# End of the batch pipeline: two of the second-to-last batch's feed-forward tiles deferred past the unit loop, and the last batch's attention output read directly from PSUM

A Trainium2 kernel in raw Bass, reviewed for correctness before it was run.

## The reference

~~~python
import numpy as np
import jax
import jax.numpy as jnp
def _softmax(x, axis=-1):
    return jax.nn.softmax(x, axis=axis)
def _gelu(x):
    return jax.nn.gelu(x, approximate=True)
def _silu(x):
    return jax.nn.silu(x)
def _sigmoid(x):
    return jax.nn.sigmoid(x)
def _layernorm(x, axis=-1, eps=1e-05):
    m = jnp.mean(x, axis=axis, keepdims=True)
    v = jnp.var(x, axis=axis, keepdims=True)
    return (x - m) / jnp.sqrt(v + eps)
def _scatter_add(tgt, idx, src, axis=0):
    return tgt.at[idx].add(src)
def _segment_sum(src, seg, n):
    return jax.ops.segment_sum(src, seg, n)
kernel_name = 'mk_flamingo_gated_d1_seqx_r2_28b499'
def setup_inputs(seed: int=0):
    np.random.seed(seed)
    _w = jnp.asarray
    def _rec_inputs():
        import jax
        import jax.numpy as jnp
        _rk = jax.random.key(seed)
        x = -0.0002928 + 1 * jax.random.normal(jax.random.fold_in(_rk, 1), (8, 512, 512), jnp.float32)
        _lenS = 512 - jax.random.randint(jax.random.fold_in(_rk, 7), (8,), 0, max(1, 512 // 4) + 1, jnp.int32)
        _lenS2 = 77 - jax.random.randint(jax.random.fold_in(_rk, 8), (8,), 0, max(1, 77 // 4) + 1, jnp.int32)
        _ctx_768P = jax.random.normal(jax.random.fold_in(_rk, 11), (8, 16, 384), jnp.float32)
        _ctx_768c = jax.random.dirichlet(jax.random.fold_in(_rk, 511), 0.3 * jnp.ones((16,), jnp.float32), (8, 77))
        _ctx_768t = jnp.einsum('bsk,bkd->bsd', _ctx_768c, _ctx_768P)
        _ctx_768t = _ctx_768t * jax.lax.rsqrt(jnp.mean(jnp.square(_ctx_768t)) + 1e-12) * 0.953939
        ctx_768 = 2.09791e-05 + 1.00001 * (_ctx_768t + 0.3 * jax.random.normal(jax.random.fold_in(_rk, 611), (8, 77, 384), jnp.float32))
        _validS = jnp.arange(512)[None, :] < _lenS[:, None]
        _validS2 = jnp.arange(77)[None, :] < _lenS2[:, None]
        _causal = jnp.tril(jnp.ones((512, 512), dtype=bool))
        mask_BxS2_bf1 = jnp.ones((8, 77), dtype=bool)
        _g = jax.random.normal(jax.random.fold_in(_rk, 9001), (2, 1), jnp.float32)
        _g = jnp.sign(_g) * jnp.maximum(jnp.abs(_g), 1.0) + (_g == 0) * 1.0
        g_xattn = _g[0]
        g_ffn = _g[1]
        return (x, ctx_768, mask_BxS2_bf1, g_xattn, g_ffn)
    x, ctx_768, mask_BxS2_bf1, g_xattn, g_ffn = _rec_inputs()
    def _L0_xattn_setup():
        import jax, jax.numpy as jnp
        import numpy as np
        import math
        B, N, M = (4, 512, 512)
        DIM, CTX_DIM = (512, 384)
        HEADS, DIM_HEAD = (16, 64)
        INNER = HEADS * DIM_HEAD
        def layer_norm(t, g, eps=1e-05):
            mean = jnp.mean(t, axis=-1, keepdims=True)
            var = jnp.mean((t - mean) ** 2, axis=-1, keepdims=True)
            return (t - mean) * jax.lax.rsqrt(var + eps) * g
        key = jax.random.key(seed)
        ks = jax.random.split(key, 8)
        return {'x': jax.random.normal(ks[0], (B, N, DIM), jnp.float32), 'context': jax.random.normal(ks[1], (B, M, CTX_DIM), jnp.float32), 'mask': jnp.ones((B, M), dtype=bool), 'g_norm': jnp.ones((DIM,), jnp.float32), 'null_kv': jax.random.normal(ks[2], (2, DIM_HEAD), jnp.float32), 'Wq': jax.random.normal(ks[3], (DIM, INNER), jnp.float32) * DIM ** (-0.5), 'Wkv': jax.random.normal(ks[4], (CTX_DIM, 2 * INNER), jnp.float32) * CTX_DIM ** (-0.5), 'Wout': jax.random.normal(ks[5], (INNER, DIM), jnp.float32) * INNER ** (-0.5), 'g_out': jnp.ones((DIM,), jnp.float32)}
    _L0_xattn_all = _L0_xattn_setup()
    _L0_xattn_in = {k: v for k, v in _L0_xattn_all.items() if k in ('g_norm', 'null_kv', 'Wq', 'Wkv', 'Wout', 'g_out')}
    del _L0_xattn_all
    def _L0_ffn_setup():
        import jax, jax.numpy as jnp
        import numpy as np
        NUM_OPS, B, T, D = (8, 8, 256, 512)
        key = jax.random.key(seed)
        k1, k2, k3, k4 = jax.random.split(key, 4)
        x = jax.random.normal(k1, (B, T, D), dtype=jnp.float32)
        W = jax.random.normal(k2, (NUM_OPS, D, D), dtype=jnp.float32) * 0.02
        b = jnp.zeros((NUM_OPS, D), dtype=jnp.float32)
        logits = 0.001 * jax.random.normal(k3, (NUM_OPS,), dtype=jnp.float32)
        u = jax.random.uniform(k4, (NUM_OPS,), dtype=jnp.float32, minval=1e-06, maxval=1.0 - 1e-06)
        return {'x': x, 'W': W, 'b': b, 'logits': logits, 'u': u}
    _L0_ffn_all = _L0_ffn_setup()
    _L0_ffn_in = {k: v for k, v in _L0_ffn_all.items() if k in ('W', 'b', 'logits', 'u')}
    del _L0_ffn_all
    return {'x': x, 'ctx_768': ctx_768, 'mask_BxS2_bf1': mask_BxS2_bf1, 'g_xattn': g_xattn, 'g_ffn': g_ffn, 'L0_xattn_g_norm': _L0_xattn_in['g_norm'], 'L0_xattn_null_kv': _L0_xattn_in['null_kv'], 'L0_xattn_Wq': _L0_xattn_in['Wq'], 'L0_xattn_Wkv': _L0_xattn_in['Wkv'], 'L0_xattn_Wout': _L0_xattn_in['Wout'], 'L0_xattn_g_out': _L0_xattn_in['g_out'], 'L0_ffn_W': _L0_ffn_in['W'], 'L0_ffn_b': _L0_ffn_in['b'], 'L0_ffn_logits': _L0_ffn_in['logits'], 'L0_ffn_u': _L0_ffn_in['u']}
def reference(x, ctx_768, mask_BxS2_bf1, g_xattn, g_ffn, L0_xattn_g_norm, L0_xattn_null_kv, L0_xattn_Wq, L0_xattn_Wkv, L0_xattn_Wout, L0_xattn_g_out, L0_ffn_W, L0_ffn_b, L0_ffn_logits, L0_ffn_u):
    import jax
    import jax.numpy as jnp
    def _L0_xattn_ref(x, context, mask, g_norm, null_kv, Wq, Wkv, Wout, g_out):
        import jax, jax.numpy as jnp
        import numpy as np
        import math
        B, N, M = (4, 512, 512)
        DIM, CTX_DIM = (512, 384)
        HEADS, DIM_HEAD = (16, 64)
        INNER = HEADS * DIM_HEAD
        def layer_norm(t, g, eps=1e-05):
            mean = jnp.mean(t, axis=-1, keepdims=True)
            var = jnp.mean((t - mean) ** 2, axis=-1, keepdims=True)
            return (t - mean) * jax.lax.rsqrt(var + eps) * g
        b = x.shape[0]
        scale = DIM_HEAD ** (-0.5)
        sqrt_scale = math.sqrt(scale)
        x = layer_norm(x, g_norm)
        q = x @ Wq
        kv = context @ Wkv
        k, v = jnp.split(kv, 2, axis=-1)
        def to_heads(t):
            return t.reshape(b, t.shape[1], HEADS, DIM_HEAD).transpose(0, 2, 1, 3)
        q, k, v = (to_heads(q), to_heads(k), to_heads(v))
        nk = jnp.broadcast_to(null_kv[0], (b, HEADS, 1, DIM_HEAD))
        nv = jnp.broadcast_to(null_kv[1], (b, HEADS, 1, DIM_HEAD))
        k = jnp.concatenate([nk, k], axis=2)
        v = jnp.concatenate([nv, v], axis=2)
        q = q * sqrt_scale
        k = k * sqrt_scale
        sim = jnp.einsum('bhid,bhjd->bhij', q, k)
        max_neg = -jnp.finfo(sim.dtype).max
        full_mask = jnp.pad(mask, ((0, 0), (1, 0)), constant_values=True)
        sim = jnp.where(full_mask[:, None, None, :], sim, max_neg)
        attn = jax.nn.softmax(sim.astype(jnp.float32), axis=-1).astype(sim.dtype)
        out = jnp.einsum('bhij,bhjd->bhid', attn, v)
        out = out.transpose(0, 2, 1, 3).reshape(b, -1, INNER)
        out = out @ Wout
        return layer_norm(out, g_out)
    def _L0_ffn_ref(x, W, b, logits, u):
        import jax, jax.numpy as jnp
        import numpy as np
        NUM_OPS, B, T, D = (8, 8, 256, 512)
        gumbel = -jnp.log(-jnp.log(u))
        idx = jnp.argmax(jax.nn.log_softmax(logits) + gumbel)
        out = jnp.einsum('btd,de->bte', x, W[idx]) + b[idx]
        return out
    x = x + jnp.tanh(g_xattn[0]) * _L0_xattn_ref(_layernorm(x, axis=-1), ctx_768, mask_BxS2_bf1, L0_xattn_g_norm, L0_xattn_null_kv, L0_xattn_Wq, L0_xattn_Wkv, L0_xattn_Wout, L0_xattn_g_out)
    x = x + jnp.tanh(g_ffn[0]) * _L0_ffn_ref(_layernorm(x, axis=-1), L0_ffn_W, L0_ffn_b, L0_ffn_logits, L0_ffn_u)
    return x
_drawn_inputs = setup_inputs
def setup_inputs(seed=0):
    import zlib
    import numpy as np
    out = dict(_drawn_inputs(seed))
    spreads = {'L0_xattn_g_norm': (1.0, 0.2), 'L0_xattn_g_out': (1.0, 0.2), 'L0_ffn_b': (0.0, 0.1)}
    factors = {}
    for name, (base, spread) in spreads.items():
        noise = np.random.default_rng([zlib.crc32(name.encode()), seed]).standard_normal(out[name].shape)
        drawn = base * np.exp(spread * noise) if base else spread * noise
        out[name] = jnp.asarray(drawn.astype(out[name].dtype))
    for name, factor in factors.items():
        out[name] = (out[name] * factor).astype(out[name].dtype)
    return out
~~~

## The kernel before

This version passed the check below.

Parts that the change does not touch are left out, as marked.

~~~python
from contextlib import ExitStack
import concourse.bass as bass
from concourse import mybir
F32 = mybir.dt.float32
F32R = mybir.dt.float32r
U32 = mybir.dt.uint32
U8 = mybir.dt.uint8
ALU = mybir.AluOpType
ACT = mybir.ActivationFunctionType
AX = mybir.AxisListType
P = 128
EPS = 1e-5
MASKED = 3.0e38
DH = 64
def flamingo_program(nc, x, ctx_t, mask, g_xattn, g_ffn, g_norm, null_kv, w_q, w_kv, w_out, g_out,
                     ffn_w, ffn_b, ffn_logits, ffn_u, out):
    B, N, D = x.shape
    C, BJ = ctx_t.shape
    J = BJ // B
    JN = J + 1
    INNER = w_q.shape[1]
    E = ffn_w.shape[0]
    TT = N // P
    DC = D // P
    CC = C // P
    NU = INNER // P
    HALF = NU // 2
    W2 = 2 * JN
    JH = BJ // 2
    KB = 6
    VT = (BJ + P - 1) // P
# ... lines 32 to 35 left out
    def sb(name, shape, dt=F32):
        return stack.enter_context(nc.sbuf_tensor(name, shape, dt))
    def sem(name):
        return stack.enter_context(nc.semaphore(name))
    k_dram = nc.dram_tensor("k_dram", (INNER, BJ), F32, kind="Internal").ap()
    v_dram = nc.dram_tensor("v_dram", (BJ, INNER), F32, kind="Internal").ap()
    with stack:
        ps = stack.enter_context(nc.psum_tensor("ps", [P, 8, 512], F32))
        SCORE, WORK = 4, 5
# ... lines 45 to 81 left out
        with early:
            def esb(name, shape, dt=F32):
                return early.enter_context(nc.sbuf_tensor(name, shape, dt))
# ... lines 85 to 159 left out
        s_xt_hi = sem("s_xt_hi")
        s_y = sem("s_y")
        s_zn = sem("s_zn")
        s_zt_hi = sem("s_zt_hi")
# ... lines 164 to 173 left out
        s_x_var = sem("s_x_var")
        s_y_bn = sem("s_y_bn")
        s_y_mv = sem("s_y_mv")
        s_y_var = sem("s_y_var")
        s_yg = sem("s_yg")
        s_x1 = sem("s_x1")
        s_z_bn = sem("s_z_bn")
# ... lines 181 to 183 left out
        s_zt_lo = sem("s_zt_lo")
        s_res = sem("s_res")
        s_sub = sem("s_sub")
        s_prob = sem("s_prob")
# ... lines 188 to 195 left out
        W_K, W_V, W_Q, W_O = 0, CC, 2 * CC, 2 * CC + DC
        W_F = W_O + NU // 2
        W_END = W_F + DC // 2
        def stage_of(n):
            s = stage[:, n % 3, :]
            return s if n < W_O else s.rearrange("p (a d) -> p a d", a=2)
        def parts_of(n):
            if n < W_V:
                return wk_hi[:, n, :], wk_lo[:, n, :], None
            if n < W_Q:
                return wv_hi[:, n - W_V, :], wv_lo[:, n - W_V, :], None
            if n < W_O:
                c = n - W_Q
                return wq_hi[:, c, :], wq_lo[:, c, :], gn[:, c:c + 1]
            if n < W_F:
                c = 2 * (n - W_O)
                return wo_hi[:, c:c + 2, :], wo_lo[:, c:c + 2, :], None
            c = 2 * (n - W_F)
            return wf_hi[:, c:c + 2, :], wf_lo[:, c:c + 2, :], tanh_g[:, 1:2]
        EARLY_V = 2
        KEY_SPLITS = {7: CC + 2, 9: W_Q, 11: W_Q + 1, 12: W_Q + 2, 15: W_Q + 3}
        def value_rows(n):
            return n // 2, min(P, BJ - n // 2 * P)
        def when(engine, semaphore, count):
            if not isinstance(count, int) or count > 0:
                engine.wait_ge(semaphore, count)
        def splits_in(b, u):
            if isinstance(b, int) and b == 0:
                return {1: [W_O], 2: [W_O + 1], 4: [W_O + 2], 5: [W_O + 3], 6: [W_F], 7: [W_F + 1]}.get(u, [])
            return []
        def run(engine, slot):
            for u in range(NU):
                slot(0, u)
            with engine.Fori(1, B - 1) as b:
# ... lines 230 to 235 left out
        def has(b):
            if isinstance(b, int):
                return b < B, b + 1 < B, 0 < b < B
            return True, True, True
        def unit_back(b, u, lag):
            there = not isinstance(b, int) or 0 <= NU * b + u - lag < NU * B
            return there, (u - lag) % NU
        X_STATS_A, X_STATS_B = {0: [0], 1: [2]}, {0: [1], 1: [3]}
        X_NORM_A, X_NORM_B = {1: [0], 2: [2, 3]}, {1: [1]}
        X_TURN_5, X_TURN_7 = {1: [0], 3: [3]}, {1: [1], 2: [2]}
        ring = [("v", 0), ("x", 0), ("x", 1), ("v", 1), ("x", 2), ("x", 3), ("v", 2), ("v", 3)]
        V_LATE = {0: (4, 5), 1: (6, 7), 2: (8, 9)}
        assert 2 * VT == 10 and TT == 4
        psum_scores = ps[:, SCORE, 0:2 * W2].rearrange("p (g j) -> p g j", j=JN)
        block = stack.enter_context(nc.Block())
        @block.sync
        def _(sp):
# ... lines 253 to 262 left out
            def load_x(b, t):
                sp.dma_start(xin[:, t, :], x_tok[bass.ds(b * N + t * P, P), :]).then_inc(s_x_in[t], 16)
            for c in range(CC):
                sp.dma_start(ctx_in[:, c, :], ctx_t[c * P:(c + 1) * P, :]).then_inc(s_ctx_in[c], 16)
# ... lines 267 to 292 left out
            for i in range(KB):
                sp.wait_ge(s_k_out[i], 32 if i + KB < NU else 16)
            load_keys(0, 1)
            sp.wait_ge(s_v_out[0], 16)
# ... lines 297 to 314 left out
            def batch(b):
                cur, nxt, _ = has(b)
                prev = not (isinstance(b, int) and b == 0)
                if cur and prev:
                    when(sp, s_pv_mm, NU * b)
                    load_values(b, 1)
                if nxt:
                    for h in range(2):
                        when(sp, s_k_lo[h], 2 * (b + 1))
                        load_keys(b + 1, h)
                    if not (isinstance(b, int) and b + 2 >= B):
                        for t in range(TT):
                            when(sp, s_xt_mm, TT * (b + 1) + t + 1)
                            load_x(b + 2, t)
                    when(sp, s_pv_mm, NU * b + HALF)
                    load_values(b + 1, 0)
                if prev:
                    for t in range(TT):
                        when(sp, s_res, TT * (b - 1) + t + 1)
                        sp.dma_start(out_tok[bass.ds((b - 1) * N + t * P, P), :], row[:, t, :])\
                            .then_inc(s_out, 16)
                if cur:
                    if prev:
                        when(sp, s_out, 16 * TT * b)
                    sp.dma_start(x_res[:], x_tok[bass.ds(b * N, N), :].rearrange("(t p) d -> p t d", p=P))\
                        .then_inc(s_res_in, 16)
            batch(0)
            with sp.Fori(1, B - 2) as b:
                batch(b)
            batch(B - 2)
            batch(B - 1)
            batch(B)
            sp.wait_ge(s_out, 16 * TT * B)
        @block.tensor
        def _(pe):
            def three(out_ap, terms, first, last):
                mm = None
                for n, (a_hi, a_lo, b_hi, b_lo) in enumerate(terms):
                    pe.matmul(out_ap, a_hi, b_hi, start=(first and n == 0), stop=False)
                    pe.matmul(out_ap, a_lo, b_hi, start=False, stop=False)
                    mm = pe.matmul(out_ap, a_hi, b_lo, start=False, stop=(last and n == len(terms) - 1))
                return mm
            def turn_x(b, t, bank):
                pe.wait_ge(s_ident, 2)
                when(pe, s_xn, TT * b + t + 1)
                for c in range(DC):
                    mm = pe.transpose(ps[:, bank, c * P:(c + 1) * P], xin[:, t, c * P:(c + 1) * P], ident[:])
                mm.then_inc(s_xt_mm, 1)
            def keys(j, chunks_of_k):
                c, h = j // 2, j % 2
                cols, toks = slice(c * P, (c + 1) * P), slice(h * JH, (h + 1) * JH)
                return three(ps[:, (j + 2) % 8, 0:JH],
                             [(wk_hi[:, k, cols], wk_lo[:, k, cols], ctx_hi[:, k, toks], ctx_lo[:, k, toks])
                              for k in chunks_of_k], chunks_of_k[0] == 0, chunks_of_k[-1] == CC - 1)
            def values(n, bank):
                m, rows = value_rows(n)
                toks, cols = slice(m * P, m * P + rows), slice(n % 2 * 512, (n % 2 + 1) * 512)
                three(ps[0:rows, bank, :],
                      [(ctx_hi[:, k, toks], ctx_lo[:, k, toks], wv_hi[:, k, cols], wv_lo[:, k, cols])
                       for k in range(CC)], True, True).then_inc(s_v_mm, 1)
# ... lines 375 to 393 left out
            def scores(b, u, half):
                for tt in range(2):
                    toks = slice((2 * half + tt) * P, (2 * half + tt + 1) * P)
                    mm = three(ps[:, SCORE, tt * W2:(tt + 1) * W2],
                               [(q_hi[:, toks], q_lo[:, toks], k_bd[:, 0, u, :], k_bd[:, 1, u, :])], True, True)
                mm.then_inc(s_s_mm, 1)
            def turn_z(b, t, bank):
                when(pe, s_zn, TT * (b - 1) + t + 1)
                for c in range(DC):
                    mm = pe.transpose(ps[:, bank, c * P:(c + 1) * P], zn[:, t % 2, c * P:(c + 1) * P], ident[:])
                mm.then_inc(s_zt_mm, 1)
            def feed_forward(b, t, bank):
                when(pe, s_zt_lo, TT * (b - 1) + t + 1)
                i = t % 2
                three(ps[:, bank, :], [(zt_hi[:, i, c, :], zt_lo[:, i, c, :], wf_hi[:, c, :], wf_lo[:, c, :])
                                       for c in range(DC)], True, True).then_inc(s_f_mm, 1)
            def slot(b, u):
# ... lines 411 to 431 left out
                if pv:
                    when(pe, s_masked, 2 * g if cur else 2 * NU * B)
                    if not cur:
                        when(pe, s_o_lo, g - 2)
                    when(pe, s_prob, g - 1)
                    for e in range(2):
                        for t in range(TT):
                            mm = pe.transpose(ps[0:JN, WORK + 1 + e, t * P:(t + 1) * P],
                                              prob[:, u % 2, 2 * t + e, :], ident[:])
                        mm.then_inc(s_pt_mm, 1)
                if yv:
                    when(pe, s_o_lo, g - 2)
                    if yu % 2 == 0 and not (isinstance(b, int) and b > 1):
                        pe.wait_ge(s_w_lo, W_O + yu // 2 + 1)
                    for t in range(TT):
                        if yu == 0 and not (isinstance(b, int) and b == 0):
                            when(pe, s_y, TT * (b - 1) + t + 1)
                        toks = slice(t * P, (t + 1) * P)
                        three(ps[:, t, :], [(o_hi[:, toks], o_lo[:, toks], wo_hi[:, yu, :], wo_lo[:, yu, :])],
                              yu == 0, yu == NU - 1).then_inc(s_y_mm, 1)
                if cur:
                    if u % HALF == 0:
                        when(pe, s_k_lo[u // HALF], 2 * (b + 1))
                        if isinstance(b, int) and b == 0:
                            pe.wait_ge(s_null, 1)
                    if u < 2 and not pv:
                        when(pe, s_masked, 2 * g)
                    when(pe, s_q_lo, g + 1)
                    for t in X_TURN_5.get(u, []) if nxt else []:
                        turn_x(b + 1, t, WORK)
                    if prev and u >= 5:
                        turn_z(b, u - 4, WORK)
                    scores(b, u, 0)
                if pv:
                    when(pe, s_pt, 2 * (g - 1))
                    if vu % HALF == 0:
                        vb = b if u >= 2 else b - 1
                        when(pe, s_v_in[vu // HALF], 16 * (vb + 1))
                        if isinstance(b, int) and b == 0:
                            pe.wait_ge(s_null_v, 16)
                    for e in range(2):
                        cols = slice(vu * P + e * DH, vu * P + (e + 1) * DH)
                        mm = pe.matmul(ps[DH * e:DH * (e + 1), WORK + 1, :], v_sb[:, cols], p_t[:, e, :],
                                       start=True, stop=True)
                    mm.then_inc(s_pv_mm, 1)
                if late:
                    values(late[1], (late[1] - 4) % 4)
                for t in X_TURN_7.get(u, []) if nxt else []:
                    turn_x(b + 1, t, WORK + 2)
                if prev and u == 4:
                    turn_z(b, 0, WORK + 2)
                if prev and u >= 5:
                    if u == 5 and not (isinstance(b, int) and b > 1):
                        pe.wait_ge(s_w_lo, W_END)
                    feed_forward(b, u - 5, WORK + 2)
                    if u == 7:
                        when(pe, s_o_lo, g - 1)
                        feed_forward(b, 3, WORK + 1)
                if cur:
                    when(pe, s_masked, 2 * g + 1)
                    scores(b, u, 1)
            run(pe, slot)
            turn_z(B, 0, SCORE)
            turn_z(B, 1, SCORE + 1)
            for t in range(TT):
                pe.wait_ge(s_y, TT * (B - 1) + t + 1)
                feed_forward(B, t, t)
                if t + 2 < TT:
                    turn_z(B, t + 2, SCORE + t + 2)
        @block.scalar
        def _(act):
            def split_hi(n):
                hi, _, factor = parts_of(n)
                act.wait_ge(s_stage_in[n % 3], 16 * (n // 3 + 1))
                if n == W_Q:
                    act.wait_ge(s_gn_in, 16)
                if factor is None:
                    act.activation(hi, stage_of(n), ACT.Copy).then_inc(s_w_hi, 1)
                else:
                    act.activation(hi, stage_of(n), ACT.Copy, scale=factor).then_inc(s_w_hi, 1)
            def x_hi(b, t, bank):
                when(act, s_xt_mm, TT * b + t + 1)
                act.activation(xt_hi[:, b % 2, :, t * P:(t + 1) * P],
                               ps[:, bank, :].rearrange("p (c n) -> p c n", c=DC), ACT.Copy).then_inc(s_xt_hi, 1)
            act.dma_start(route[:, 0, :], ffn_logits.rearrange("(a e) -> a e", a=1)).then_inc(s_route_in, 16)
            act.dma_start(route[:, 1, :], ffn_u.rearrange("(a e) -> a e", a=1)).then_inc(s_route_in, 16)
            for c in range(CC):
                act.wait_ge(s_ctx_in[c], 16)
                act.activation(ctx_hi[:, c, :], ctx_in[:, c, :], ACT.Copy).then_inc(s_ctx_hi, 1)
                split_hi(c)
            def values_left(n, bank):
                m, rows = value_rows(n)
                if m >= 2:
                    act.wait_ge(s_v_out[m % 2], 16 * (m // 2))
                act.wait_ge(s_v_mm, n + 1)
                act.activation(v_st[0:rows, m % 2, 0:512], ps[0:rows, bank, :], ACT.Copy).then_inc(s_v_act, 1)
            act.wait_ge(s_route_in, 32)
            act.activation(route[:, 2, :], route[:, 1, :], ACT.Ln).then_inc(s_ra, 1)
# ... lines 530 to 540 left out
            for j in range(2 * NU):
                c, h = j // 2, j % 2
                if h == 0:
                    if c >= KB:
                        act.wait_ge(s_k_out[c % KB], 16)
                    act.wait_ge(s_k_mm, j + 1)
                    act.activation(k_st[:, c % KB, 0:JH], ps[:, (j + 2) % 8, 0:JH], ACT.Copy,
                                   scale=DH ** -0.5).then_inc(s_k_act, 1)
                if j in KEY_SPLITS:
# ... lines 550 to 566 left out
                    act.activation(k_bd[rows, 0, h * HALF:(h + 1) * HALF, JN * e:JN * e + J], k_raw[rows, h],
                                   ACT.Copy).then_inc(s_k_hi[h], 1)
            keys_hi(0, 0)
            def y_out(b, t):
                when(act, s_y_mm, TT * (b * NU - 1) + t + 1)
                act.activation(row[:, t, :], ps[:, t, :], ACT.Copy).then_inc(s_y, 1)
            def norm_z(b, t):
                when(act, s_z_nmr, TT * (b - 1) + t + 1)
                act.activation(zn[:, t % 2, :], row[:, t, :], ACT.Identity, bias=z_nmr[:, t:t + 1],
                               scale=z_rstd[:, t:t + 1]).then_inc(s_zn, 1)
            def z_hi(b, t, bank):
                when(act, s_zt_mm, TT * (b - 1) + t + 1)
                if t >= 2:
                    when(act, s_f_mm, TT * (b - 1) + t - 1)
                act.activation(zt_hi[:, t % 2, :, :], ps[:, bank, :].rearrange("p (c n) -> p c n", c=DC),
                               ACT.Copy).then_inc(s_zt_hi, 1)
            def slot(b, u):
                cur, nxt, prev = has(b)
                g = b * NU + u
                sv, _ = unit_back(b, u, 1)
                pv, _ = unit_back(b, u, 2)
                if prev and u >= 5:
                    norm_z(b, u - 4)
                if cur:
                    when(act, s_s_mm, 2 * g)
                    when(act, s_q_mm, g + 1)
                    act.activation(q_hi[:], ps[:, WORK, :], ACT.Copy).then_inc(s_q_hi, 1)
                if sv:
                    when(act, s_sub, g)
# ... lines 596 to 599 left out
                if nxt and u == NU - 1:
                    keys_hi(b + 1, 0)
                if isinstance(b, int) and b == 0 and u in V_LATE:
                    values_left(V_LATE[u][0], (V_LATE[u][0] - 4) % 4)
                if pv:
                    when(act, s_pv_mm, g - 2)
                    for e in range(2):
                        when(act, s_pt_mm, 2 * (g - 2) + e + 1)
                        act.activation(p_t[:, e, :], ps[0:JN, WORK + 1 + e, :], ACT.Copy).then_inc(s_pt, 1)
                if prev and u == 4:
                    norm_z(b, 0)
                if prev and u == 2:
                    when(act, s_res_in, 16 * b)
                    for t in range(3):
                        y_out(b, t)
                for t in X_TURN_5.get(u, []) if nxt else []:
                    x_hi(b + 1, t, WORK)
                if prev and u >= 5:
                    z_hi(b, u - 4, WORK)
                if pv:
                    when(act, s_y_mm, TT * (g - 2))
                    when(act, s_pv_mm, g - 1)
                    act.activation(o_hi[:], ps[:, WORK + 1, :], ACT.Copy).then_inc(s_o_hi, 1)
                for t in X_TURN_7.get(u, []) if nxt else []:
                    x_hi(b + 1, t, WORK + 2)
                if prev and u == 4:
                    z_hi(b, 0, WORK + 2)
                if prev and u == 2:
                    y_out(b, 3)
                for n in splits_in(b, u):
                    if n == W_O + 2:
                        act.wait_ge(s_v_mm, 2 * VT)
                    split_hi(n)
            run(act, slot)
            when(act, s_res_in, 16 * B)
            for t in range(TT):
                y_out(B, t)
            norm_z(B, 0)
            norm_z(B, 1)
            z_hi(B, 0, SCORE)
            z_hi(B, 1, SCORE + 1)
            for t in (2, 3):
                norm_z(B, t)
                z_hi(B, t, SCORE + t)
        @block.vector
        def _(dve):
            def split_lo(n):
                hi, lo, factor = parts_of(n)
                dve.wait_ge(s_w_hi, n + 1)
                if factor is None:
                    dve.tensor_tensor(lo, stage_of(n), hi.bitcast(F32), ALU.subtract).then_inc(s_w_lo, 1)
                else:
                    dve.scalar_tensor_tensor(out=lo, in0=stage_of(n), scalar=factor, in1=hi.bitcast(F32),
                                             op0=ALU.mult, op1=ALU.subtract).then_inc(s_w_lo, 1)
            def after(semaphore, count):
                if not isinstance(count, int):
                    count = dve.snap(dve.to_reg(count))
                    dve.wait_ge(s_ctx_lo, 1)
                dve.wait_ge(semaphore, count)
            def x_stats(b, t):
                dve.wait_ge(s_x_in[t], 16 * (b + 1))
                dve.bn_stats(x_stat[:, t, :], xin[:, t, :]).then_inc(s_x_bn, 1)
                after(s_x_bn, TT * b + t + 1)
                dve.bn_aggr(x_mv[:, t, :], x_stat[:, t, :]).then_inc(s_x_mv, 1)
                dve.wait_ge(s_x_mv, TT * b + t + 1)
                dve.tensor_scalar(x_var[:, t:t + 1], x_mv[:, t, 1:2], 1.0 + EPS, EPS * EPS,
                                  ALU.mult, ALU.add).then_inc(s_x_var, 1)
            def x_norm(b, t):
                when(dve, s_x_rstd, TT * b + t + 1)
                dve.tensor_scalar(xin[:, t, :], xin[:, t, :], x_mv[:, t, 0:1], x_rstd[:, t:t + 1],
                                  ALU.subtract, ALU.mult).then_inc(s_xn, 1)
            def x_lo(b, t, bank):
                when(dve, s_xt_hi, TT * b + t + 1)
                cols = slice(t * P, (t + 1) * P)
                dve.tensor_tensor(xt_lo[:, b % 2, :, cols], ps[:, bank, :].rearrange("p (c n) -> p c n", c=DC),
                                  xt_hi[:, b % 2, :, cols].bitcast(F32), ALU.subtract).then_inc(s_xt_lo, 1)
            def values_right(n, bank):
                m, rows = value_rows(n)
                if m >= 2:
                    dve.wait_ge(s_v_out[m % 2], 16 * (m // 2))
                dve.wait_ge(s_v_mm, n + 1)
                dve.tensor_copy(v_st[0:rows, m % 2, 512:1024], ps[0:rows, bank, :]).then_inc(s_v_dve, 1)
            dve.memset(k_bd[:, 0].bitcast(F32), 0.0).then_inc(s_kz, 1)
            dve.memset(k_bd[:, 1].bitcast(F32), 0.0).then_inc(s_kz, 1)
# ... lines 684 to 694 left out
            dve.tensor_scalar(route[:, 5, :], route[:, 0, :], route[:, 8, 0:1], route[:, 9, 1:2],
                              ALU.add, ALU.subtract).then_inc(s_rd, 1)
            dve.wait_ge(s_mask_in, 16)
            dve.tensor_scalar(mask_bias[:, :, 0:J], mask_u8[:].rearrange("p (b j) -> p b j", b=B), 1.0, MASKED,
# ... lines 699 to 707 left out
            for j in range(2 * NU):
                c, h = j // 2, j % 2
                if h == 1:
                    if c >= KB:
                        dve.wait_ge(s_k_out[c % KB], 16)
                    dve.wait_ge(s_k_mm, j + 1)
                    dve.tensor_scalar(k_st[:, c % KB, JH:2 * JH], ps[:, (j + 2) % 8, 0:JH], DH ** -0.5, None,
                                      ALU.mult).then_inc(s_k_dve, 1)
                if j in KEY_SPLITS:
# ... lines 717 to 734 left out
            dve.wait_ge(s_tanh, 1)
            dve.tensor_scalar(gout[:], gout[:], tanh_g[:, 0:1], None, ALU.mult)
            def keys_lo(b, h):
                for e in range(2):
# ... lines 739 to 744 left out
            keys_lo(0, 0)
            def y_stats(b, tiles):
                for t in tiles:
                    when(dve, s_y, TT * (b - 1) + t + 1)
                    dve.bn_stats(y_stat[:, t, :], row[:, t, :]).then_inc(s_y_bn, 1)
            def y_aggregate(b, tiles):
                after(s_y_bn, TT * (b - 1) + tiles[-1] + 1)
                for t in tiles:
                    dve.bn_aggr(y_mv[:, t, :], y_stat[:, t, :]).then_inc(s_y_mv, 1)
            def y_variance(b, tiles):
                dve.wait_ge(s_y_mv, TT * (b - 1) + tiles[-1] + 1)
                span = slice(tiles[0], tiles[-1] + 1)
                dve.tensor_scalar(y_var[:, span], y_mv[:, span, 1], EPS, None, ALU.add).then_inc(s_y_var, 1)
            def y_gain(b, t):
                dve.scalar_tensor_tensor(out=row[:, t, :], in0=row[:, t, :], scalar=y_mv[:, t, 0:1], in1=gout[:],
                                         op0=ALU.subtract, op1=ALU.mult).then_inc(s_yg, 1)
            def x1(b, t, powers):
                when(dve, s_y_rstd, powers)
                dve.wait_ge(s_yg, TT * (b - 1) + t + 1)
                dve.scalar_tensor_tensor(out=row[:, t, :], in0=row[:, t, :], scalar=y_rstd[:, t:t + 1],
                                         in1=x_res[:, t, :], op0=ALU.mult, op1=ALU.add).then_inc(s_x1, 1)
            def z_stats(b, t):
                dve.wait_ge(s_x1, TT * (b - 1) + t + 1)
                dve.bn_stats(z_stat[:, t, :], row[:, t, :]).then_inc(s_z_bn, 1)
            def z_aggregate(b, t):
                after(s_z_bn, TT * (b - 1) + t + 1)
                dve.bn_aggr(z_mv[:, t, :], z_stat[:, t, :]).then_inc(s_z_mv, 1)
            def z_variance(b, t):
                dve.wait_ge(s_z_mv, TT * (b - 1) + t + 1)
                dve.tensor_scalar(z_var[:, t:t + 1], z_mv[:, t, 1:2], EPS, None, ALU.add).then_inc(s_z_var, 1)
            def x1_stats(b, t):
                z_stats(b, t)
                z_aggregate(b, t)
                z_variance(b, t)
            def z_shift(b, t):
                when(dve, s_z_rstd, TT * (b - 1) + t + 1)
                dve.scalar_tensor_tensor(out=z_nmr[:, t:t + 1], in0=z_mv[:, t, 0:1], scalar=-1.0,
                                         in1=z_rstd[:, t:t + 1], op0=ALU.mult, op1=ALU.mult).then_inc(s_z_nmr, 1)
            def z_lo(b, t, bank):
                when(dve, s_zt_hi, TT * (b - 1) + t + 1)
                dve.tensor_tensor(zt_lo[:, t % 2, :, :], ps[:, bank, :].rearrange("p (c n) -> p c n", c=DC),
                                  zt_hi[:, t % 2, :, :].bitcast(F32), ALU.subtract).then_inc(s_zt_lo, 1)
            def result(b, t, bank):
                when(dve, s_x1b, TT * (b - 1) + t + 1)
                when(dve, s_f_mm, TT * (b - 1) + t + 1)
                dve.tensor_tensor(row[:, t, :], ps[:, bank, :], row[:, t, :], ALU.add).then_inc(s_res, 1)
            def unmask(b, u, half):
                when(dve, s_s_mm, 2 * (b * NU + u) + half + 1)
                dve.tensor_tensor(prob[:, u % 2, 4 * half:4 * half + 4, :], psum_scores,
                                  mask_bias[:, bass.ds(b, 1), :].to_broadcast([P, 4, JN]),
                                  ALU.add).then_inc(s_masked, 1)
            def slot(b, u):
                cur, nxt, prev = has(b)
                g = b * NU + u
                sv, _ = unit_back(b, u, 1)
                pv, _ = unit_back(b, u, 2)
                first = isinstance(b, int) and b == 0 and u == 0
                if prev and u == 3:
                    y_stats(b, [2, 3])
                    y_aggregate(b, [0, 1, 2, 3])
                    y_variance(b, [0, 1, 2, 3])
                if prev and u == 4:
                    x1_stats(b, 0)
                if prev and u >= 5:
                    z_shift(b, u - 4)
                if prev and u in (4, 5, 6):
                    y_gain(b, u - 3)
                    x1(b, u - 3, b)
                for t in X_NORM_A.get(u, []) if nxt else []:
                    x_norm(b + 1, t)
                for t in X_STATS_A.get(u, []) if nxt and not first else []:
                    x_stats(b + 1, t)
                if cur:
                    when(dve, s_q_hi, g + 1)
                    dve.tensor_tensor(q_lo[:], ps[:, WORK, :], q_hi[:].bitcast(F32), ALU.subtract)\
                        .then_inc(s_q_lo, 1)
                if sv:
                    when(dve, s_exp, g)
                    dve.tensor_reduce(s_sum[:], prob[:, (u - 1) % 2, :, :], AX.X, ALU.add).then_inc(s_sum_ok, 1)
                    when(dve, s_sum_ok, g)
                    when(dve, s_prob, g - 1)
                    dve.reciprocal(s_rcp[:], s_sum[:]).then_inc(s_rcp_ok, 1)
                if prev and u == 4:
                    z_shift(b, 0)
                if prev and u in (4, 5, 6):
                    x1_stats(b, u - 3)
                if prev and u == 3:
                    y_gain(b, 0)
                    x1(b, 0, b)
                if cur and u == 2:
                    keys_lo(b, 1)
                if nxt and u == NU - 1:
                    keys_lo(b + 1, 0)
                for t in X_STATS_B.get(u, []) if nxt and not first else []:
                    x_stats(b + 1, t)
                for t in X_NORM_B.get(u, []) if nxt else []:
                    x_norm(b + 1, t)
                if isinstance(b, int) and b == 0 and u == 5:
                    dve.wait_ge(s_bias_in, 16)
                    dve.tensor_scalar(bias[:], bias[:], tanh_g[:, 1:2], None, ALU.mult).then_inc(s_bias, 1)
                if cur:
                    if u == 0 and isinstance(b, int) and b == 0:
                        dve.wait_ge(s_mask, 1)
                    when(dve, s_pt_mm, 2 * (g - 1))
                    unmask(b, u, 0)
                if isinstance(b, int) and b == 0 and u in V_LATE:
                    values_right(V_LATE[u][1], (V_LATE[u][1] - 4) % 4)
                for t in (0, 1) if first else ():
                    x_stats(b + 1, t)
                for t in X_TURN_5.get(u, []) if nxt else []:
                    x_lo(b + 1, t, WORK)
                if prev and u >= 5:
                    z_lo(b, u - 4, WORK)
                if prev and u == 2:
                    y_stats(b, [0, 1])
                if pv:
                    when(dve, s_o_hi, g - 1)
                    dve.tensor_tensor(o_lo[:], ps[:, WORK + 1, :], o_hi[:].bitcast(F32), ALU.subtract)\
                        .then_inc(s_o_lo, 1)
                for t in X_TURN_7.get(u, []) if nxt else []:
                    x_lo(b + 1, t, WORK + 2)
                if prev and u == 4:
                    z_lo(b, 0, WORK + 2)
                if prev and u >= 5:
                    result(b, u - 5, WORK + 2)
                if prev and u == 7:
                    result(b, 3, WORK + 1)
                if cur:
                    unmask(b, u, 1)
                    when(dve, s_masked, 2 * g + 2)
                    dve.tensor_reduce(s_top[:], prob[:, u % 2, :, :], AX.X, ALU.max).then_inc(s_top_ok, 1)
                for n in splits_in(b, u):
                    split_lo(n)
            run(dve, slot)
            for t in (0, 2):
                n = t + 1
                if t == 0:
                    y_stats(B, [0])
                    y_stats(B, [1])
                y_aggregate(B, [t])
                y_aggregate(B, [n])
                y_variance(B, [t])
                y_gain(B, t)
                y_variance(B, [n])
                x1(B, t, B + t)
                if t:
                    z_lo(B, 0, SCORE)
                y_gain(B, n)
                if t:
                    z_lo(B, 1, SCORE + 1)
                z_stats(B, t)
                x1(B, n, B + n)
                z_aggregate(B, t)
                z_stats(B, n)
                z_variance(B, t)
                if t == 0:
                    y_stats(B, [2])
                z_aggregate(B, n)
                z_variance(B, n)
                z_shift(B, t)
                if t == 0:
                    y_stats(B, [3])
                if t:
                    result(B, 0, 0)
                z_shift(B, n)
            z_lo(B, 2, SCORE + 2)
            result(B, 1, 1)
            z_lo(B, 3, SCORE + 3)
            result(B, 2, 2)
            result(B, 3, 3)
        @block.gpsimd
        def _(pool):
            def spread(ap):
                return ap.rearrange("p (g o) -> p g o", o=1).to_broadcast([P, 2 * TT, JN])
            def x_power(b, t):
                when(pool, s_x_var, TT * b + t + 1)
# ... lines 921 to 926 left out
            def add_bias(b, t):
                when(pool, s_zn, TT * (b - 1) + t + 1)
                pool.tensor_tensor(row[:, t, :], row[:, t, :], bias[:], ALU.add).then_inc(s_x1b, 1)
            pool.dma_start(gates[:, 0:1], g_xattn.partition_broadcast(P)).then_inc(s_const_in, 16)
            pool.dma_start(gates[:, 1:2], g_ffn.partition_broadcast(P)).then_inc(s_const_in, 16)
# ... lines 932 to 937 left out
            pool.dma_start(mask_u8[:], mask.rearrange("b j -> (b j)").partition_broadcast(P)).then_inc(s_mask_in, 16)
            pool.dma_start(gout[:], g_out.partition_broadcast(P)).then_inc(s_gout_in, 16)
            pool.memset(half_neg[:], -0.5)
            pool.memset(ident[:], 0.0).then_inc(s_ident, 1)
# ... lines 942 to 946 left out
            def slot(b, u):
# ... lines 948 to 960 left out
                if sv:
                    when(pool, s_rcp_ok, g)
                    pool.tensor_tensor(prob[:, i, :, :], prob[:, i, :, :], spread(s_rcp[:]), ALU.mult)\
                        .then_inc(s_prob, 1)
                for t in {0: [0, 1], 1: [2, 3]}.get(u, []) if nxt else []:
                    x_power(b + 1, t)
                if prev and u >= 4:
# ... lines 968 to 987 left out
_INS = ["x", "ctx_768", "mask_BxS2_bf1", "g_xattn", "g_ffn", "L0_xattn_g_norm", "L0_xattn_null_kv", "L0_xattn_Wq",
        "L0_xattn_Wkv", "L0_xattn_Wout", "L0_xattn_g_out", "L0_ffn_W", "L0_ffn_b", "L0_ffn_logits", "L0_ffn_u"]
def kernel(**inputs):
# ... lines 991 to 996 left out
    for name in _INS:
# ... lines 998 to 1006 left out
        args.append(nc.dram_tensor(f"in_{name}", a.shape, mb.dt.from_np(a.dtype), kind="ExternalInput").ap())
    shape = inputs["x"].shape
    args.append(nc.dram_tensor("out_0", shape, mb.dt.float32, kind="ExternalOutput").ap())
# ... lines 1010 to 1013 left out
~~~

## The change

The change shortens the critical path at the end of the kernel. Feed-forward tiles 2 and 3 of batch B-2 move out of the last unit slot into the tail, where TensorE would otherwise wait for the last batch's normalisation. Their results go to the idle `xin` buffer, so the last batch can reuse `row`. The ScalarE copy of the last batch's attention output is dropped: VectorE takes its statistics and its first scaled difference straight from PSUM banks 0 to 3.

~~~diff
--- before.py
+++ after.py
@@ -213,8 +213,11 @@
             c = 2 * (n - W_F)
             return wf_hi[:, c:c + 2, :], wf_lo[:, c:c + 2, :], tanh_g[:, 1:2]
         EARLY_V = 2
         KEY_SPLITS = {7: CC + 2, 9: W_Q, 11: W_Q + 1, 12: W_Q + 2, 15: W_Q + 3}
+        LATE_FF = (2, 3)
+        def ends(b):
+            return isinstance(b, int) and b == B - 1
         def value_rows(n):
             return n // 2, min(P, BJ - n // 2 * P)
         def when(engine, semaphore, count):
             if not isinstance(count, int) or count > 0:
@@ -327,16 +330,22 @@
                             when(sp, s_xt_mm, TT * (b + 1) + t + 1)
                             load_x(b + 2, t)
                     when(sp, s_pv_mm, NU * b + HALF)
                     load_values(b + 1, 0)
+                if isinstance(b, int) and b == B:
+                    for t in LATE_FF:
+                        sp.wait_ge(s_res, TT * (B - 2) + t + 1)
+                        sp.dma_start(out_tok[(B - 2) * N + t * P:(B - 2) * N + (t + 1) * P, :], xin[:, t, :])\
+                            .then_inc(s_out, 16)
                 if prev:
-                    for t in range(TT):
+                    tiles = LATE_FF[0] if ends(b) else TT
+                    for t in range(tiles):
                         when(sp, s_res, TT * (b - 1) + t + 1)
                         sp.dma_start(out_tok[bass.ds((b - 1) * N + t * P, P), :], row[:, t, :])\
                             .then_inc(s_out, 16)
                 if cur:
                     if prev:
-                        when(sp, s_out, 16 * TT * b)
+                        when(sp, s_out, 16 * (TT * (b - 1) + tiles))
                     sp.dma_start(x_res[:], x_tok[bass.ds(b * N, N), :].rearrange("(t p) d -> p t d", p=P))\
                         .then_inc(s_res_in, 16)
             batch(0)
             with sp.Fori(1, B - 2) as b:
@@ -482,22 +491,26 @@
                     turn_z(b, 0, WORK + 2)
                 if prev and u >= 5:
                     if u == 5 and not (isinstance(b, int) and b > 1):
                         pe.wait_ge(s_w_lo, W_END)
-                    feed_forward(b, u - 5, WORK + 2)
-                    if u == 7:
+                    if not (ends(b) and u - 5 in LATE_FF):
+                        feed_forward(b, u - 5, WORK + 2)
+                    if u == 7 and not ends(b):
                         when(pe, s_o_lo, g - 1)
                         feed_forward(b, 3, WORK + 1)
                 if cur:
                     when(pe, s_masked, 2 * g + 1)
                     scores(b, u, 1)
             run(pe, slot)
+            for t in LATE_FF:
+                feed_forward(B - 1, t, WORK - 1 + t)
             turn_z(B, 0, SCORE)
             turn_z(B, 1, SCORE + 1)
             for t in range(TT):
-                pe.wait_ge(s_y, TT * (B - 1) + t + 1)
+                pe.wait_ge(s_yg, TT * (B - 1) + t + 1)
                 feed_forward(B, t, t)
                 if t + 2 < TT:
+                    pe.wait_ge(s_res, TT * (B - 2) + t + 3)
                     turn_z(B, t + 2, SCORE + t + 2)
         @block.scalar
         def _(act):
             def split_hi(n):
@@ -575,9 +588,9 @@
                 act.activation(zn[:, t % 2, :], row[:, t, :], ACT.Identity, bias=z_nmr[:, t:t + 1],
                                scale=z_rstd[:, t:t + 1]).then_inc(s_zn, 1)
             def z_hi(b, t, bank):
                 when(act, s_zt_mm, TT * (b - 1) + t + 1)
-                if t >= 2:
+                if t >= 2 or isinstance(b, int) and b == B:
                     when(act, s_f_mm, TT * (b - 1) + t - 1)
                 act.activation(zt_hi[:, t % 2, :, :], ps[:, bank, :].rearrange("p (c n) -> p c n", c=DC),
                                ACT.Copy).then_inc(s_zt_hi, 1)
             def slot(b, u):
@@ -630,11 +643,8 @@
                     if n == W_O + 2:
                         act.wait_ge(s_v_mm, 2 * VT)
                     split_hi(n)
             run(act, slot)
-            when(act, s_res_in, 16 * B)
-            for t in range(TT):
-                y_out(B, t)
             norm_z(B, 0)
             norm_z(B, 1)
             z_hi(B, 0, SCORE)
             z_hi(B, 1, SCORE + 1)
@@ -754,10 +764,10 @@
             def y_variance(b, tiles):
                 dve.wait_ge(s_y_mv, TT * (b - 1) + tiles[-1] + 1)
                 span = slice(tiles[0], tiles[-1] + 1)
                 dve.tensor_scalar(y_var[:, span], y_mv[:, span, 1], EPS, None, ALU.add).then_inc(s_y_var, 1)
-            def y_gain(b, t):
-                dve.scalar_tensor_tensor(out=row[:, t, :], in0=row[:, t, :], scalar=y_mv[:, t, 0:1], in1=gout[:],
+            def y_gain(b, t, y):
+                dve.scalar_tensor_tensor(out=row[:, t, :], in0=y, scalar=y_mv[:, t, 0:1], in1=gout[:],
                                          op0=ALU.subtract, op1=ALU.mult).then_inc(s_yg, 1)
             def x1(b, t, powers):
                 when(dve, s_y_rstd, powers)
                 dve.wait_ge(s_yg, TT * (b - 1) + t + 1)
@@ -783,12 +793,12 @@
             def z_lo(b, t, bank):
                 when(dve, s_zt_hi, TT * (b - 1) + t + 1)
                 dve.tensor_tensor(zt_lo[:, t % 2, :, :], ps[:, bank, :].rearrange("p (c n) -> p c n", c=DC),
                                   zt_hi[:, t % 2, :, :].bitcast(F32), ALU.subtract).then_inc(s_zt_lo, 1)
-            def result(b, t, bank):
+            def result(b, t, bank, to=row):
                 when(dve, s_x1b, TT * (b - 1) + t + 1)
                 when(dve, s_f_mm, TT * (b - 1) + t + 1)
-                dve.tensor_tensor(row[:, t, :], ps[:, bank, :], row[:, t, :], ALU.add).then_inc(s_res, 1)
+                dve.tensor_tensor(to[:, t, :], ps[:, bank, :], row[:, t, :], ALU.add).then_inc(s_res, 1)
             def unmask(b, u, half):
                 when(dve, s_s_mm, 2 * (b * NU + u) + half + 1)
                 dve.tensor_tensor(prob[:, u % 2, 4 * half:4 * half + 4, :], psum_scores,
                                   mask_bias[:, bass.ds(b, 1), :].to_broadcast([P, 4, JN]),
@@ -807,9 +817,9 @@
                     x1_stats(b, 0)
                 if prev and u >= 5:
                     z_shift(b, u - 4)
                 if prev and u in (4, 5, 6):
-                    y_gain(b, u - 3)
+                    y_gain(b, u - 3, row[:, u - 3, :])
                     x1(b, u - 3, b)
                 for t in X_NORM_A.get(u, []) if nxt else []:
                     x_norm(b + 1, t)
                 for t in X_STATS_A.get(u, []) if nxt and not first else []:
@@ -828,9 +838,9 @@
                     z_shift(b, 0)
                 if prev and u in (4, 5, 6):
                     x1_stats(b, u - 3)
                 if prev and u == 3:
-                    y_gain(b, 0)
+                    y_gain(b, 0, row[:, 0, :])
                     x1(b, 0, b)
                 if cur and u == 2:
                     keys_lo(b, 1)
                 if nxt and u == NU - 1:
@@ -864,47 +874,56 @@
                 for t in X_TURN_7.get(u, []) if nxt else []:
                     x_lo(b + 1, t, WORK + 2)
                 if prev and u == 4:
                     z_lo(b, 0, WORK + 2)
-                if prev and u >= 5:
+                if prev and u >= 5 and not (ends(b) and u - 5 in LATE_FF):
                     result(b, u - 5, WORK + 2)
-                if prev and u == 7:
+                if prev and u == 7 and not ends(b):
                     result(b, 3, WORK + 1)
                 if cur:
                     unmask(b, u, 1)
                     when(dve, s_masked, 2 * g + 2)
                     dve.tensor_reduce(s_top[:], prob[:, u % 2, :, :], AX.X, ALU.max).then_inc(s_top_ok, 1)
                 for n in splits_in(b, u):
                     split_lo(n)
             run(dve, slot)
+            def y_stats_psum(t):
+                dve.wait_ge(s_y_mm, TT * (B * NU - 1) + t + 1)
+                dve.bn_stats(y_stat[:, t, :], ps[:, t, :]).then_inc(s_y_bn, 1)
             for t in (0, 2):
                 n = t + 1
                 if t == 0:
-                    y_stats(B, [0])
-                    y_stats(B, [1])
+                    y_stats_psum(0)
+                    y_stats_psum(1)
                 y_aggregate(B, [t])
                 y_aggregate(B, [n])
                 y_variance(B, [t])
-                y_gain(B, t)
+                if t == 0:
+                    dve.wait_ge(s_res_in, 16 * B)
+                else:
+                    result(B - 1, t, WORK - 1 + t, xin)
+                y_gain(B, t, ps[:, t, :])
                 y_variance(B, [n])
                 x1(B, t, B + t)
                 if t:
                     z_lo(B, 0, SCORE)
-                y_gain(B, n)
+                if t:
+                    result(B - 1, n, WORK - 1 + n, xin)
+                y_gain(B, n, ps[:, n, :])
                 if t:
                     z_lo(B, 1, SCORE + 1)
                 z_stats(B, t)
                 x1(B, n, B + n)
                 z_aggregate(B, t)
                 z_stats(B, n)
                 z_variance(B, t)
                 if t == 0:
-                    y_stats(B, [2])
+                    y_stats_psum(2)
                 z_aggregate(B, n)
                 z_variance(B, n)
                 z_shift(B, t)
                 if t == 0:
-                    y_stats(B, [3])
+                    y_stats_psum(3)
                 if t:
                     result(B, 0, 0)
                 z_shift(B, n)
             z_lo(B, 2, SCORE + 2)
~~~

## The check

The check is the build for the chip, then a run in the instruction-level simulator with its race detector on. The run must end, and the outputs must be finite and agree with the reference within bounds. The ways it can end:

A. it passes
B. a data race: two accesses to the same memory (SBUF, PSUM or DRAM) that nothing orders, a PSUM bank conflict among them
C. a semaphore race: a wait that different increments can meet, or an increment or clear that is not ordered with a wait and can change what the wait sees
D. deadlock or hang: instructions wait on each other for ever, whether the build finds the cycle, the simulator stops, or the run times out
E. NaN or inf turns up in an output or on the way
F. wrong values: finite, but they differ from the reference by more than the check allows
G. a read of memory that was never written or still holds another tile's data, or an access out of bounds
H. the build refuses the kernel: no space, an operand or instruction that the hardware rules do not allow, or a check of the builder such as low-precision accumulation
I. the chip stops the program with an error

## The review, before the run

Numbers used: B=8, TT=4, NU=8, SCORE=4, WORK=5. Static slots exist for b=B-1, as `has` requires, so `ends(b)` is true there and nowhere else.

**PSUM banks 6 and 7.** The deferred `feed_forward(B - 1, t, WORK - 1 + t)` uses bank 6 for t=2 and bank 7 for t=3. Bank 6 was last read by `o_hi` and `o_lo` of the last unit. TensorE's final output-projection slot waits `s_o_lo` to g-2 = 64, the last value. Bank 7 was last read by the second `p_t` copy, covered by the `s_pt` wait before the last PV matmul. Reuse by `turn_z(B, t + 2, ...)` waits `s_res` at 24+3 and 24+4, which are exactly `result(B-1,2)` and `result(B-1,3)`. Safe.

**PSUM banks 0 to 3.** `y_stats_psum` waits `s_y_mm` at 4*63+t+1, the same count `y_out` used. The overwriting `feed_forward(B, t, t)` now waits `s_yg` at 28+t+1. `s_yg` rises four per batch in tile order. `y_gain` follows the aggregate that waited for `bn_stats`, so both reads of the bank are finished.

**zt halves.** Tiles 2 and 3 of B-2 stay in `zt_hi` and `zt_lo` until the tail. `z_hi(B,0)` now waits `s_f_mm` at 27 and `z_hi(B,1)` at 28, which are the two deferred matmul groups. `z_lo` follows `s_zt_hi`. `zn` is safe because ScalarE already waited for the transposes of B-1's tiles.

**row.** Tiles 0 and 1 are stored by SP before `x_res` is reloaded. VectorE waits `s_res_in` at 16*B before the first `y_gain`, which covers both the stores and the new `x_res`. Tiles 2 and 3 are never stored from `row` for B-2. `result(B-1,t,...,xin)` reads them just before `y_gain(B,t,...)` overwrites them.

That is a write after a read on one in-order engine with no wait between. VectorE starts the later instruction after the earlier one has consumed its input, so only a read after a write would need a semaphore. This place deserves the least trust, because it relies on program order alone.

**x_res.** The reload now starts after only two results, `s_res` ≥ 26. `result(B-1,1)` ends slot u=6. `x1(B-1,3)` starts that slot, and `z_stats(B-1,3)` waits `s_x1` for it. All four reads of the old `x_res` are finished.

**xin.** Its last load is batch B-1, made by `batch(B-3)`. It is normalised and transposed in slot B-2, and VectorE's `x_lo` follows `s_xt_hi`, which follows `s_xt_mm`. No later load or read touches it except the two new stores, which wait `s_res` 27 and 28.

**s_out.** Stores number 24 from batches 0..5, then 2, then 2+4, which makes 32. The middle wait is 16*(4*6+2), all issued so far. The last is 16*32. No wait is met by a partial set.

**Order of increments.** `s_f_mm` and `s_res` still rise in tile order: B-1's tiles 2 and 3 precede B's tile 0 on both engines.

**Deadlock.** The deferred matmuls need only `z_lo(B-1,2/3)`, produced inside the run. VectorE's two new results need those matmuls and Pool's earlier `add_bias`. `turn_z(B,0)` needs `z_shift(B,0)`, which comes in VectorE's first tail trip, before it waits for any deferred result. `feed_forward(B,0)` needs `z_lo(B,0)`, which follows `result(B-1,2)`. `turn_z(B,3)` needs `z_shift(B,3)`, which follows `result(B,0)`, which needs `feed_forward(B,0)` and Pool's `add_bias(B,0)`. No cycle. No remaining wait in the code shown needs the dropped last four `s_y` increments.

**Rules and numerics.** Each new VectorE instruction has one PSUM tensor input, 512 fp32 columns, and fp32 SBUF output. Every visible `y_gain` call has the new argument. The arithmetic is unchanged, with one copy removed. The Pool tail is not shown and the change does not touch it.

Chances: A 87%, B 6%, C 1%, D 2%, E 0.5%, F 1.5%, G 0.5%, H 1%, I 0.5%.

Forecast: A

## The result

The version failed with a data race.

~~~text
RaceCondition: Single-core race (core 0)
WRITE(row) without proper synchronization with prior op READ(row) which is DVE instruction #994, but this WRITE is only synchronized with DVE instructions through #991.
Prior Instruction I-4051 : DVE TensorTensor wait:S[s_f_mm]>=27 out=[dt.float32@xin_set+1024:[[2048, 128], [1, 512]]] in=[dt.float32@ps_set+3072:[[4096, 128], [1, 512]], dt.float32@row_set+1024:[[2048, 128], [1, 512]]] op=AluOpType.add  update:S[s_res]++1
Current Instruction I-4052 : DVE TensorScalarPtr out=[dt.float32@row_set+1024:[[2048, 128], [1, 512]]] in=[dt.float32@ps_set+1024:[[4096, 128], [1, 512]], dt.float32@y_mv_set+4:[[8, 128], [1, 1]], dt.float32@gout_set:[[512, 128], [1, 512]]] op0=AluOpType.subtract reverse0=False op1=AluOpType.mult reverse1=False apply_transpose=False is_tensor_scalar_addr=False is_scalar_tensor_tensor=True is_tensor_tensor_scan=False negate_second_output=False  update:S[s_yg]++1
~~~

## The repair

A later version passed the same check. Against the failing version:

~~~diff
--- before.py
+++ after.py
@@ -890,30 +890,34 @@
                 dve.wait_ge(s_y_mm, TT * (B * NU - 1) + t + 1)
                 dve.bn_stats(y_stat[:, t, :], ps[:, t, :]).then_inc(s_y_bn, 1)
             for t in (0, 2):
                 n = t + 1
                 if t == 0:
                     y_stats_psum(0)
                     y_stats_psum(1)
                 y_aggregate(B, [t])
                 y_aggregate(B, [n])
+                if t:
+                    result(B - 1, t, WORK - 1 + t, xin)
                 y_variance(B, [t])
                 if t == 0:
                     dve.wait_ge(s_res_in, 16 * B)
                 else:
-                    result(B - 1, t, WORK - 1 + t, xin)
+                    dve.wait_ge(s_res, TT * (B - 2) + t + 1)
                 y_gain(B, t, ps[:, t, :])
+                if t:
+                    result(B - 1, n, WORK - 1 + n, xin)
                 y_variance(B, [n])
                 x1(B, t, B + t)
                 if t:
                     z_lo(B, 0, SCORE)
                 if t:
-                    result(B - 1, n, WORK - 1 + n, xin)
+                    dve.wait_ge(s_res, TT * (B - 2) + n + 1)
                 y_gain(B, n, ps[:, n, :])
                 if t:
                     z_lo(B, 1, SCORE + 1)
                 z_stats(B, t)
                 x1(B, n, B + n)
                 z_aggregate(B, t)
                 z_stats(B, n)
                 z_variance(B, t)
                 if t == 0:
~~~

## Which parts matter

Each of these was run through the same check:

- only the part of the repair at lines 899 to 899 (from `y_variance(B, [t])`) of the failing version: failed with a data race ("RaceCondition: Single-core race (core 0) / WRITE(xin) without proper synchronization with prior op WRITE(xin) which is DVE instruction #993, but this WRITE is only synchronized with DVE instructions through #991. / Prior Instruction I-4049 : DVE TensorTensor wait:S[s_f_mm]>=27 out=[dt.float32@xin_set+1024:[[2048, 128], [1, 512]]] in=[dt.float32@ps_set+3072:[[4096, 128], [1, 512]], dt.float32@row_set+1024:[[2048, 128], [1, 512]]] op=AluOpType.add  update:S[s_res]++1")
- only the part of the repair at lines 903 to 905 (from `result(B - 1, t, WORK - 1 + t, xin)`) of the failing version: deadlocked ("DeadlockException: Deadlock detected! / simulate(): machine quiescent with 38 timeline(s) still parked — deadlock: /   core 0 I-2284: parked on DeviceAcquire { device: Engine { engine: PE, component: WAIT_STAGE }, role: OTHER, parts: DeviceParts { mask: 65535, mode: 0 } }")
- only the part of the repair at lines 910 to 910 (from `result(B - 1, n, WORK - 1 + n, xin)`) of the failing version: failed with a data race, as before
- the repair without its part at lines 899 to 899 (from `y_variance(B, [t])`) of the failing version: deadlocked ("DeadlockException: Deadlock detected! / simulate(): machine quiescent with 38 timeline(s) still parked — deadlock: /   core 0 I-2284: parked on DeviceAcquire { device: Engine { engine: PE, component: WAIT_STAGE }, role: OTHER, parts: DeviceParts { mask: 65535, mode: 0 } }")
- the repair without its part at lines 903 to 905 (from `result(B - 1, t, WORK - 1 + t, xin)`) of the failing version: failed with a data race ("RaceCondition: Single-core race (core 0) / WRITE(xin) without proper synchronization with prior op WRITE(xin) which is DVE instruction #993, but this WRITE is only synchronized with DVE instructions through #991. / Prior Instruction I-4049 : DVE TensorTensor wait:S[s_f_mm]>=27 out=[dt.float32@xin_set+1024:[[2048, 128], [1, 512]]] in=[dt.float32@ps_set+3072:[[4096, 128], [1, 512]], dt.float32@row_set+1024:[[2048, 128], [1, 512]]] op=AluOpType.add  update:S[s_res]++1")
- the repair without its part at lines 910 to 910 (from `result(B - 1, n, WORK - 1 + n, xin)`) of the failing version: failed with a data race ("RaceCondition: Single-core race (core 0) / WRITE(xin) without proper synchronization with prior op WRITE(xin) which is DVE instruction #996, but this WRITE is only synchronized with DVE instructions through #995. / Prior Instruction I-4056 : DVE TensorTensor wait:S[s_f_mm]>=28 out=[dt.float32@xin_set+1536:[[2048, 128], [1, 512]]] in=[dt.float32@ps_set+3584:[[4096, 128], [1, 512]], dt.float32@row_set+1536:[[2048, 128], [1, 512]]] op=AluOpType.add  update:S[s_res]++1")

## Why

**Fault.** In the tail's second trip (t = 2, n = 3), VectorE runs these two in a row:

`result(B - 1, t, WORK - 1 + t, xin)`
`y_gain(B, t, ps[:, t, :])`

The first reads `row[:, 2, :]` and writes `xin`. The second overwrites `row[:, 2, :]`. No VectorE wait stands between them, so the read and the later write have only program order, and the checker does not accept that as an ordering.

**The message.** The prior op waits `s_f_mm` ≥ 27 and reads `row_set+1024`, which is tile 2 (2 × 512). The current op writes the same address and carries no wait.

The trip issues `bn_aggr` for tile 2, `bn_aggr` for tile 3, the `y_variance` op, `result`, then `y_gain`. Counting back from #994 as `result`, #991 is the first `bn_aggr`. That fits: the latest VectorE wait on its own work is `dve.wait_ge(s_y_mv, ...)` in `y_variance`, at 28 + 2 + 1 = 31, met by that `bn_aggr`. With `result` issued one place earlier, the part run names #993.

**Where the order was lost.** Before the change, `result(B-1, t)` signalled `s_res`, SP stored the row and then reloaded `x_res`, and ScalarE waited `s_res_in` before refilling `row`. The new `dve.wait_ge(s_res_in, 16 * B)` keeps that chain for tiles 0 and 1 only, because `tiles` is now 2. For tiles 2 and 3 the read moved next to the overwrite. `pe.wait_ge(s_res, ...)` orders TensorE, not VectorE.

Lines 910 and 911 hold the same pattern for tile 3. The tool stopped at tile 2.

**Repair.** The curing lines are `dve.wait_ge(s_res, TT * (B - 2) + t + 1)` and its twin for `n`. `s_res` stands at 26 after the unit loop; `result(B-1,2)` makes it 27 and `result(B-1,3)` makes it 28. Each wait proves that its read of `row` has completed, so this is a real ordering and not a silenced check.

Moving each `result` earlier puts another instruction between it and its wait. By the code the move alone would not help, since the `y_variance` waits still reach only a `bn_aggr`, and the `x1` wait ahead of the tile 3 overwrite reaches only `y_gain(B, 2)`, which is issued before the moved `result` for tile 3.

**Part runs.** None separates the wait from the move.

- Line 899 alone, and the repair without 903–905, run `result(B-1,2)` twice. They stop on the second unordered write of `xin`.
- The repair without 910 does the same with `result(B-1,3)`. There #995 is `y_gain(B,2)`, which `x1` waited for.
- Lines 903–905 alone, and the repair without 899, delete `result(B-1,2)` but keep the wait for 27. In code order that wait comes first; the remaining `s_res` increments all lie behind it on the same engine, so VectorE waits for ever. The part of the message shown names an instruction parked for PE's wait stage, not the VectorE wait.
- Line 910 alone leaves the tile 2 pair untouched and races as before.

Smallest repair suggested: keep both `result` calls in place and insert the two `s_res` waits directly before the `y_gain` calls (not run). Whether the tile 3 wait is needed was not isolated by a run; the code says it is.

## On a chip

Nothing shown settles whether a chip would give wrong values. The VectorE page of the Trainium skill measures stale data for a read after a write on that engine without a semaphore, and warns that a following instruction which is not held may start early; it measures no write after a read between two instructions. Both instructions walk the tile in the same order, so the read may well stay ahead in practice, but no page guarantees it.

## The review in hindsight

The review found the exact pair and called it the place deserving least trust, then closed it with: "VectorE starts the later instruction after the earlier one has consumed its input, so only a read after a write would need a semaphore." No line of code or page was cited for that rule. It left B at 6% and forecast A.

The visible code gave the rule no support. In the visible slot code the `bn_stats` read of `row` in `y_stats` is followed by `after(s_y_bn, ...)` before `y_gain` overwrites the tile, so this write after a read has a VectorE wait on the reader's own semaphore, though `bn_aggr` needs that wait in any case. The new pair has none. Listing VectorE's waits on its own semaphores before `y_gain(B, 2)` gives `s_y_mv` at 31 as the latest, which ends at a `bn_aggr` issued before `result`. That list would have shown the gap.

The review's chain through `s_res_in` for tiles 0 and 1 is right. The same question about tiles 2 and 3 was answered with "just before", which is program order and not a wait.

## What to carry to other kernels

In hand-synchronised code under this race detector, look for a semaphore wait between two VectorE instructions even when the later one only overwrites what the earlier one read. When a change cuts the chain that ordered a buffer's reuse for some tiles, write down for each remaining tile which wait replaces it. When a wait and its producing instruction move together, check that the producer still stands before the wait on that engine exactly once: a missing one deadlocked here, and a doubled one raced.
